# A change to a kernel

A Trainium2 kernel in Tile for eight cores. Each change is traced through the code before it is run; then its result is given, and at the end why.

## The inputs

From the reference program:

~~~python
kernel_name = 'mk_macaron_d1_jaxref_r8_72aaf0'
_drawn_inputs = setup_float32
def setup_float32(seed: int=0):
    np.random.seed(seed)
    _w = jnp.asarray
    def _L0_attn_setup():
        import jax, jax.numpy as jnp
        import numpy as np
        N_HEADS = 16
        ROPE_BASE = 10000.0
        def _rope(x):
            B, L, H, Dh = x.shape
            half = Dh // 2
            inv_freq = 1.0 / ROPE_BASE ** (jnp.arange(0, half, dtype=jnp.float32) / half)
            ang = jnp.arange(L, dtype=jnp.float32)[:, None] * inv_freq[None, :]
            cos = jnp.concatenate([jnp.cos(ang), jnp.cos(ang)], axis=-1).astype(x.dtype)
            sin = jnp.concatenate([jnp.sin(ang), jnp.sin(ang)], axis=-1).astype(x.dtype)
            cos = cos[None, :, None, :]
            sin = sin[None, :, None, :]
            x1, x2 = (x[..., :half], x[..., half:])
            rot = jnp.concatenate([-x2, x1], axis=-1)
            return x * cos + rot * sin
        key = jax.random.key(0)
        k1, k2, k3 = jax.random.split(key, 3)
        B, L, D = (2, 256, 128)
        x = jax.random.normal(k1, (B, L, D), dtype=jnp.float32)
        w_qkv = jax.random.normal(k2, (3 * D, D), dtype=jnp.float32) * D ** (-0.5)
        w_out = jax.random.normal(k3, (D, D), dtype=jnp.float32) * D ** (-0.5)
        return {'x': x, 'w_qkv': w_qkv, 'w_out': w_out}
    _L0_attn_in = _L0_attn_setup()
    def _L0_ffn_setup():
        import jax, jax.numpy as jnp
        import numpy as np
        B, S, D, E, F = (2, 256, 128, 14, 256)
        key = jax.random.key(0)
        k = jax.random.split(key, 4)
        h = jax.random.normal(k[0], (B, S, D), dtype=jnp.float32)
        router_w = jax.random.normal(k[1], (D, E), dtype=jnp.float32) * 0.02
        w1 = jax.random.uniform(k[2], (E, D, F), dtype=jnp.float32, minval=-1.0, maxval=1.0) * float(np.sqrt(6.0 / D))
        w2 = jax.random.uniform(k[3], (E, F, D), dtype=jnp.float32, minval=-1.0, maxval=1.0) * float(np.sqrt(6.0 / F))
        b1 = jnp.zeros((E, F), dtype=jnp.float32)
        b2 = jnp.zeros((E, D), dtype=jnp.float32)
        return {'h': h, 'router_w': router_w, 'w1': w1, 'b1': b1, 'w2': w2, 'b2': b2}
    _L0_ffn_in = _L0_ffn_setup()
    _d = {'L0_attn_x': _L0_attn_in['x'], 'L0_attn_w_qkv': _L0_attn_in['w_qkv'], 'L0_attn_w_out': _L0_attn_in['w_out'], 'L0_ffn_router_w': _L0_ffn_in['router_w'], 'L0_ffn_w1': _L0_ffn_in['w1'], 'L0_ffn_b1': _L0_ffn_in['b1'], 'L0_ffn_w2': _L0_ffn_in['w2'], 'L0_ffn_b2': _L0_ffn_in['b2']}
    _x0 = _d['L0_attn_x']
    _d['L0_attn_x'] = jax.random.normal(jax.random.fold_in(jax.random.key(0), 1), (4, 1024, 128), dtype=_x0.dtype)
    del _x0
    return _d
def setup_float32(seed=0):
    import zlib
    import numpy as np
    out = dict(_drawn_inputs(seed))
    spreads = {'L0_ffn_b1': (0.0, 0.711), 'L0_ffn_b2': (0.0, 0.684)}
    factors = {}
    for name, (base, spread) in spreads.items():
        noise = np.random.default_rng([zlib.crc32(name.encode()), seed]).standard_normal(out[name].shape)
        drawn = base * np.exp(spread * noise) if base else spread * noise
        out[name] = jnp.asarray(drawn.astype(out[name].dtype))
    for name, factor in factors.items():
        out[name] = (out[name] * factor).astype(out[name].dtype)
    return out
def setup_inputs():
    return {k: jnp.asarray(v).astype(jnp.bfloat16) for k, v in setup_float32(0).items()}
~~~

## The kernel

This version passes the check below.

~~~python
from contextlib import nullcontext
from functools import partial
import numpy as np
import ml_dtypes
import concourse.tile as tile
from concourse import mybir
import concourse.bass as bass
from concourse.libnrt import (
    PhysicalAddress,
    get_dma_mask_from_physical,
    logical_to_physical_core_id,
)
BF = mybir.dt.bfloat16
F32 = mybir.dt.float32
U32 = mybir.dt.uint32
AF = mybir.ActivationFunctionType
OP = mybir.AluOpType
ENG = mybir.EngineType
NE = 14
SCALE = 8.0 ** -0.5
SAFE = 64.0
def input_shard_spec():
    return {"L0_attn_x": (("core_a", "core_b"), "hbm", None)}
def _tables():
    p = np.arange(128)
    d = p % 8
    inv = 1.0 / 10000.0 ** (np.arange(4, dtype=np.float32) / 4.0)
    ang = np.arange(1024, dtype=np.float32)[:, None] * inv[None, :].astype(np.float32)
    perm = (4 * np.arange(128)[None, :] + np.arange(4)[:, None]).reshape(-1)
    perm = np.concatenate([perm, 512 + perm])
    c, s = np.cos(ang)[perm], np.sin(ang)[perm]
    cos = c[:, d % 4].T
    sin = s[:, d % 4].T
    tab = np.zeros((2, 128, 1024), np.float32)
    for h in range(2):
        tab[h, :, :512] = cos[:, h * 512 : h * 512 + 512]
        tab[h, :, 512:] = sin[:, h * 512 : h * 512 + 512]
    cf = np.zeros((128, 176), np.float32)
    cf[:, :14] = np.arange(14)[None, :]
    cf[:, 160:] = p[:, None] // 8 == np.arange(16)[None, :]
    cf[:, 18:22] = -0.5
    cf[:, 22] = np.e
    cf[:, 32:160] = np.eye(128)
    cb = np.eye(128).astype(np.float32)
    sel = np.zeros((NE, NE, 128), np.float32)
    for e in range(NE):
        sel[e, e, :] = 1.0
    bf = ml_dtypes.bfloat16
    blk = p[:, None] // 8 == p[None, :] // 8
    blob = np.concatenate([cf.view(bf), cb.astype(bf), blk.astype(bf)], axis=1)
    return tab.astype(bf), blob, sel.astype(bf)
def kernel(tc, ins, outs):
    nc = tc.nc
    x_in, out = ins["L0_attn_x"], outs[0]
    tab_np, cb_np, sel_np = _tables()
    tab_d = nc.inline_tensor(tab_np, name="rope_tab")
    cb_d = nc.inline_tensor(cb_np, name="const_bf16")
    sel_d = nc.inline_tensor(sel_np, name="const_sel")
    pid = nc.sync.partition_id()
    with (
        tc.sbuf_pool(name="const", bufs=1) as cp,
        tc.sbuf_pool(name="work", bufs=2) as wp,
        tc.sbuf_pool(name="probs", bufs=8) as prp,
        tc.psum_pool(name="ps", bufs=1) as pp,
    ):
        x0 = cp.tile([128, 4, 128], BF, name="x0")
        nc.sync.dma_start(out=x0[:], in_=x_in[0].rearrange("(p t) d -> p t d", t=4))
        cblob = cp.tile([128, 608], BF, name="cblob")
        nc.scalar.dma_start(out=cblob[:], in_=cb_d[:, :])
        w1 = cp.tile([128, NE, 256], BF, name="w1")
        nc.sync.dma_start(out=w1[:], in_=ins["L0_ffn_w1"][:, :, :].rearrange("e d f -> d e f"))
        rw = cp.tile([128, NE], BF, name="rw")
        nc.scalar.dma_start(out=rw[:], in_=ins["L0_ffn_router_w"][:, :])
        sel = cp.tile([NE, NE, 128], BF, name="sel")
        nc.scalar.dma_start(out=sel[:], in_=sel_d[:, :, :])
        bias = cp.tile([NE, 384], BF, name="bias")
        wq = cp.tile([128, 4, 128], BF, name="wq")
        nc.scalar.dma_start(
            out=wq[:, :3], in_=ins["L0_attn_w_qkv"][:, :].rearrange("(c p) d -> p c d", p=128)
        )
        nc.scalar.dma_start(out=wq[:, 3], in_=ins["L0_attn_w_out"][:, :])
        w2 = cp.tile([128, NE, 2, 128], BF, name="w2")
        nc.sync.dma_start(
            out=w2[:], in_=ins["L0_ffn_w2"][:, :, :].rearrange("e (p c) d -> p e c d", c=2)
        )
        tab = cp.tile([128, 1024], BF, name="tab")
        nc.sync.dma_start(
            out=tab[:], in_=tab_d[bass.ds(pid % 2, 1), :, :].rearrange("o p f -> p (o f)")
        )
        cf = cblob[:, :352].bitcast(F32)
        ident = cblob[:, 352:480]
        blk = cblob[:, 480:]
        identf = cf[:, 32:160]
        iota = cf[:, :NE]
        neghalf = cf[:, 18:22]
        w1v = w1[:].rearrange("d e (f c) -> d e c f", c=2)
        b1v = bias[:, :256].rearrange("e (f c) -> e c f", c=2)
        b2v = bias[:, 256:]
        warm = cp.tile([128, 512], BF, name="warm")
        nc.vector.memset(warm[:], 0.0)
        def keep_warm(k, tag="acc", bufs=1):
            pz = pp.tile([128, 512], F32, tag=tag, name="pz", bufs=bufs)
            for _ in range(k):
                nc.tensor.matmul(pz[:], warm[:, :128], warm[:], start=True, stop=True)
        vaug = cp.tile([128, 8, 4, 4, 32], BF, name="vaug")
        vflat = vaug[:].rearrange("p k i (w jj) c -> p k (i w) jj c", jj=2)
        nc.gpsimd.memset(vaug[:, :4], 0.0)
        nc.vector.memset(vaug[:, 4:], 0.0)
        nc.gpsimd.dma_start(out=bias[:, :256], in_=ins["L0_ffn_b1"][:, :])
        nc.gpsimd.dma_start(out=bias[:, 256:], in_=ins["L0_ffn_b2"][:, :])
        wT = cp.tile([128, 6, 128], BF, name="wT")
        def prep_weights():
            pw = pp.tile([128, 4, 128], BF, tag="o", name="pw")
            for c in range(4):
                nc.tensor.transpose(pw[:, c], wq[:, c], ident)
            nc.scalar.copy(wT[:, :4], pw[:])
            for c in range(2):
                src = wT[:, c].rearrange("p (h t u) -> p h t u", t=2, u=4)
                dst = wT[:, 4 + c].rearrange("p (h t u) -> p h t u", t=2, u=4)
                nc.gpsimd.tensor_scalar(dst[:, :, 0], src[:, :, 1], -1.0, 1.0, op0=OP.mult, op1=OP.mult)
                nc.gpsimd.tensor_copy(dst[:, :, 1], src[:, :, 0])
        relaxed = [False]
        lastpow = [None]
        busy = set()
        def layernorm(xs, T):
            st = wp.tile([128, T, 6], F32, tag=f"st{T}", name="st")
            mv = wp.tile([128, T, 2], F32, tag=f"mv{T}", name="mv")
            for t in range(T):
                nc.vector.bn_stats(st[:, t], xs[:, t])
            for t in range(T):
                nc.vector.bn_aggr(mv[:, t], st[:, t])
            ve = wp.tile([128, T], F32, tag=f"ve{T}", name="ve")
            nc.vector.tensor_scalar(ve[:], mv[:, :, 1], 1e-5, None, op0=OP.add)
            rs = wp.tile([128, T], F32, tag=f"rs{T}", name="rs")
            lastpow[0] = nc.gpsimd.tensor_tensor(rs[:], ve[:], neghalf[:, :T], op=OP.pow)
            yield
            if relaxed[0]:
                yield
            h = wp.tile([128, T, 128], BF, tag=f"h{T}", name="h")
            for t in range(T):
                nc.vector.tensor_scalar(
                    h[:, t], xs[:, t], mv[:, t, 0:1], rs[:, t : t + 1], op0=OP.subtract, op1=OP.mult
                )
            return h
        def transposed(h, T, key):
            ps = pp.tile([128, T, 128], BF, tag="m", name="psT")
            for t in range(T):
                nc.tensor.transpose(ps[:, t], h[:, t], ident)
            hT = wp.tile([128, T * 128], BF, tag=f"hT{key}", name="hT", bufs=4)
            nc.vector.tensor_copy(hT[:], ps[:].rearrange("p t n -> p (t n)"))
            return hT
        def front(xs, T, use_act):
            n = T * 128
            h = yield from layernorm(xs, T)
            yield
            hT = transposed(h, T, f"f{T}")
            yield
            lg = pp.tile([128, T, 16], F32, tag="m", name="lg")
            for t in range(T):
                nc.tensor.matmul(lg[:, t, :NE], hT[:, t * 128 : t * 128 + 128], rw[:], start=True, stop=True)
            ls = wp.tile([128, T, NE], F32, tag=f"ls{T}", name="ls")
            mx = wp.tile([128, T, 8], F32, tag=f"mx{T}", name="mx")
            ix = wp.tile([128, T, 8], U32, tag=f"ix{T}", name="ix")
            oh = wp.tile([128, T, NE], BF, tag=f"oh{T}", name="oh")
            for t in range(T):
                nc.vector.max(mx[:, t], lg[:, t, :NE])
            for t in range(T):
                nc.vector.max_index(ix[:, t], mx[:, t], lg[:, t, :NE])
            ixf = wp.tile([128, T], F32, tag=f"ixf{T}", name="ixf")
            nc.vector.tensor_copy(ixf[:], ix[:, :, 0])
            for t in range(T):
                nc.vector.tensor_scalar(oh[:, t], iota, ixf[:, t : t + 1], None, op0=OP.is_equal)
            nc.vector.tensor_copy(ls[:], lg[:, :, :NE])
            yield
            if relaxed[0]:
                yield
            po = pp.tile([NE, n], BF, tag="m", name="po")
            for t in range(T):
                nc.tensor.transpose(po[:, t * 128 : t * 128 + 128], oh[:, t], ident)
            ohT = wp.tile([NE, n], BF, tag=f"ohT{T}", name="ohT", bufs=4)
            nc.vector.tensor_copy(ohT[:], po[:])
            yield
            sh = wp.tile([128, T, NE], F32, tag=f"sh{T}", name="sh")
            nc.gpsimd.tensor_tensor(
                sh[:], ls[:], mx[:, :, 0:1].to_broadcast([128, T, NE]), op=OP.subtract
            )
            ex = wp.tile([128, T, NE], F32, tag=f"ex{T}", name="ex", bufs=4)
            if use_act:
                nc.scalar.activation(ex[:], sh[:], AF.Exp)
            else:
                nc.gpsimd.tensor_tensor(
                    ex[:], cf[:, 22:23].unsqueeze(1).to_broadcast([128, T, NE]), sh[:], op=OP.pow
                )
            return hT[:], ohT[:], ex
        def gate(ex, T):
            sm = wp.tile([128, T], F32, tag=f"sm{T}", name="sm", bufs=4)
            nc.vector.reduce_sum(sm[:], ex[:], axis=mybir.AxisListType.X)
            gw = wp.tile([128, T], F32, tag=f"gw{T}", name="gw", bufs=4)
            nc.vector.reciprocal(gw[:], sm[:])
            nc.vector.tensor_scalar(gw[:], gw[:], 0.5, None, op0=OP.mult)
            return gw
        def masks_by_dma(M, ohT, T):
            n = T * 128
            dr = tc.dram_tile([NE, n], BF)
            nc.sync.dma_start(out=dr[:, :], in_=ohT)
            nc.sync.dma_start(out=M, in_=dr.unsqueeze(0).to_broadcast([128, NE, n]))
        def hidden(T, tag):
            busy.add(tag)
            return pp.tile([128, 2, T * 128], F32, tag=tag, name="hid")
        def masks(T):
            return wp.tile([128, NE, T * 128], BF, tag=f"M{T}", name="M")
        def moe_up(T, hT, ohT, M, hid, per, lead=2, pool=0):
            n = T * 128
            xm = wp.tile([128, NE, n], BF, tag=f"xm{T}", name="xm")
            chunks = [range(e0, min(e0 + per, NE)) for e0 in range(0, NE, per)]
            def prepare(es):
                ee = slice(es[0], es[-1] + 1)
                eng = nc.gpsimd if es[0] < pool * per else nc.vector
                eng.tensor_tensor(
                    xm[:, ee], M[:, ee], hT.unsqueeze(1).to_broadcast([128, len(es), n]), op=OP.mult
                )
            def up(es):
                for e in es:
                    for c in range(2):
                        nc.tensor.matmul(
                            hid[:, c], w1v[:, e, c], xm[:, e], start=(e == 0 and c == 0), stop=False,
                            skip_group_check=True,
                        )
            for k in range(min(lead, len(chunks))):
                prepare(chunks[k])
            for k in range(len(chunks)):
                yield 1
                if k + lead < len(chunks):
                    prepare(chunks[k + lead])
                up(chunks[k])
                if T == 1:
                    yield
            yield
            for c in range(2):
                nc.tensor.matmul(hid[:, c], b1v[:, c], ohT, start=False, stop=(c == 1), skip_group_check=True)
        def up_by_pe(T, cuts, hT, ohT, M, hid):
            n = T * 128
            xm = wp.tile([128, NE, n], BF, tag=f"xm{T}", name="xm")
            last = len(cuts) - 2
            def mask(k):
                e0, e1 = cuts[k], cuts[k + 1]
                pm = pp.tile([128, 4, n], F32, tag="S", name="pm", bufs=2)
                for e in range(e0, e1):
                    nc.tensor.matmul(pm[:, e - e0], sel[:, e], ohT, start=True, stop=True)
                nc.scalar.copy(M[:, e0:e1], pm[:, : e1 - e0])
            def mul(k):
                ee = slice(cuts[k], cuts[k + 1])
                nc.vector.tensor_tensor(
                    xm[:, ee], M[:, ee], hT.unsqueeze(1).to_broadcast([128, cuts[k + 1] - cuts[k], n]), op=OP.mult
                )
            def up(k):
                for e in range(cuts[k], cuts[k + 1]):
                    for c in range(2):
                        nc.tensor.matmul(
                            hid[:, c], w1v[:, e, c], xm[:, e], start=(e == 0 and c == 0), stop=False,
                            skip_group_check=True,
                        )
            mask(0)
            mask(1)
            yield
            mul(0)
            yield
            for k in range(last + 1):
                if k + 2 <= last:
                    mask(k + 2)
                if k == 0:
                    yield
                up(k)
                if k < last:
                    mul(k + 1)
                    yield
            for c in range(2):
                nc.tensor.matmul(hid[:, c], b1v[:, c], ohT, start=False, stop=(c == 1), skip_group_check=True)
        def up_aside(hT, ohT, M, hid):
            xm = wp.tile([128, NE, 128], BF, tag="xm1", name="xm")
            cuts = [0, 4, 8, 12, 14]
            for k in range(5):
                if k < 4:
                    e0, e1 = cuts[k], cuts[k + 1]
                    pm = pp.tile([128, 4, 128], F32, tag="m", name="pm")
                    for e in range(e0, e1):
                        nc.tensor.matmul(pm[:, e - e0], sel[:, e], ohT, start=True, stop=True)
                    nc.vector.tensor_copy(M[:, e0:e1], pm[:, : e1 - e0])
                    nc.vector.tensor_tensor(
                        xm[:, e0:e1], M[:, e0:e1], hT.unsqueeze(1).to_broadcast([128, e1 - e0, 128]), op=OP.mult
                    )
                if k > 0:
                    for e in range(cuts[k - 1], cuts[k]):
                        for c in range(2):
                            nc.tensor.matmul(
                                hid[:, c], w1v[:, e, c], xm[:, e], start=(e == 0 and c == 0), stop=False,
                                skip_group_check=True,
                            )
                if k < 4:
                    yield 1
            for c in range(2):
                nc.tensor.matmul(hid[:, c], b1v[:, c], ohT, start=False, stop=(c == 1), skip_group_check=True)
        def moe_gelu(hid, T):
            g = wp.tile([128, 2, T * 128], BF, tag=f"g{T}", name="g")
            nc.scalar.activation(g[:], hid[:], AF.Gelu)
            busy.discard("hid")
            return g
        def moe_down(xs, T, res, ohTs, exs, M, g, on_act, pool=(), tag="o", bufs=1, step=None, gws=None, after=None):
            n = T * 128
            per = T // len(ohTs)
            def bias2():
                for u, ohT in enumerate(ohTs):
                    s = slice(u * per * 128, (u + 1) * per * 128)
                    a = (ohT, b2v) if T == 1 else (b2v, ohT)
                    nc.tensor.matmul(po2[:, s], *a, start=False, stop=True, skip_group_check=True)
            def gates():
                gs = gws or [gate(ex, per) for ex in exs]
                return [gs[t // per][:, t % per : t % per + 1] for t in range(T)]
            gm = wp.tile([128, NE, 2, n], BF, tag=f"gm{T}", name="gm")
            po2 = pp.tile([128, n], F32, tag=tag, name="po2", bufs=bufs)
            busy.add("o")
            step = step or (2 if T == 2 else 4)
            chunks = [range(e0, min(e0 + step, NE)) for e0 in range(0, NE, step)]
            def masked(es):
                ee, ne = slice(es[0], es[-1] + 1), len(es)
                eng = nc.gpsimd if es[0] // step in pool else nc.vector
                eng.tensor_tensor(
                    gm[:, ee],
                    M[:, ee].unsqueeze(2).to_broadcast([128, ne, 2, n]),
                    g[:].unsqueeze(1).to_broadcast([128, ne, 2, n]),
                    op=OP.mult,
                )
            masked(chunks[0])
            with tc.issue_after(after[0].ins) if after else nullcontext():
                for k in pool:
                    masked(chunks[k])
            for k, es in enumerate(chunks):
                yield 1
                if k + 1 < len(chunks) and k + 1 not in pool:
                    masked(chunks[k + 1])
                for e in es:
                    for c in range(2):
                        first = e == 0 and c == 0
                        if T == 1:
                            nc.tensor.matmul(po2[:], gm[:, e, c], w2[:, e, c], start=first, stop=False, skip_group_check=True)
                        else:
                            nc.tensor.matmul(po2[:], w2[:, e, c], gm[:, e, c], start=first, stop=False, skip_group_check=True)
            gw = gates()
            bias2()
            if T == 1:
                nc.vector.scalar_tensor_tensor(
                    res[:, 0], po2[:], gw[0], xs[:, 0], op0=OP.mult, op1=OP.add
                )
                busy.discard("o")
                return
            yield
            oT = wp.tile([128, n], BF, tag=f"oT{T}", name="oT")
            if on_act:
                nc.scalar.copy(oT[:], po2[:])
            else:
                nc.vector.tensor_copy(oT[:], po2[:])
            busy.discard("o")
            yield
            pb = pp.tile([128, T, 128], BF, tag="m", name="pb")
            for t in range(T):
                nc.tensor.transpose(pb[:, t], oT[:, t * 128 : t * 128 + 128], ident)
            for t in range(T):
                nc.vector.scalar_tensor_tensor(
                    res[:, t], pb[:, t], gw[t], xs[:, t], op0=OP.mult, op1=OP.add
                )
        def run(g):
            while True:
                try:
                    next(g)
                except StopIteration as s:
                    return s.value
        x1 = cp.tile([128, 4, 128], F32, name="x1")
        qm = cp.tile([128, 16, 512], BF, name="qm")
        kvo = [cp.tile([128, 512], BF, name=f"kvo{g}") for g in range(2)]
        kvr = [cp.tile([128, 512], BF, name=f"kvr{g}") for g in range(2)]
        qs = {}
        def qkv(g):
            ts = slice(2 * g, 2 * g + 2)
            h2 = yield from layernorm(x1[:, ts], 2)
            yield
            hT = transposed(h2, 2, "a")
            yield
            tags = [dict(tag="S", bufs=2)] * 2 if g == 0 else [dict(tag="hid"), dict(tag="o")]
            pq = pp.tile([128, 2, 256], F32, name="pq", **tags[0])
            pr = pp.tile([128, 2, 256], F32, name="pr", **tags[1])
            for rot, t in ((4, pr), (0, pq)):
                for c in range(2):
                    nc.tensor.matmul(t[:, c], wT[:, (1 - c) + rot], hT[:], start=True, stop=True)
            pv = pp.tile([128, 2, 128], F32, tag="m", name="pv")
            for t in range(2):
                nc.tensor.matmul(pv[:, t], hT[:, t * 128 : t * 128 + 128], wT[:, 2], start=True, stop=True)
            rot = pr
            if g == 0:
                rot = wp.tile([128, 2, 256], BF, tag="rot", name="rot", bufs=1)
                nc.scalar.copy(rot[:], pr[:])
            nc.scalar.copy(kvo[g][:, 256:], pv[:].rearrange("p t d -> p (t d)"))
            yield
            s = slice(g * 256, g * 256 + 256)
            cos, sin = tab[:, s], tab[:, 512 + g * 256 : 768 + g * 256]
            a = wp.tile([128, 2, 256], BF, tag="ra", name="ra")
            b = wp.tile([128, 2, 256], BF, tag="rb", name="rb")
            nc.vector.tensor_tensor(a[:], pq[:], cos.unsqueeze(1).to_broadcast([128, 2, 256]), op=OP.mult)
            nc.vector.tensor_tensor(b[:], rot[:], sin.unsqueeze(1).to_broadcast([128, 2, 256]), op=OP.mult)
            nc.vector.tensor_tensor(kvo[g][:, :256], a[:, 0], b[:, 0], op=OP.add)
            q = wp.tile([128, 256], BF, tag="q", name="q")
            nc.vector.tensor_tensor(q[:], a[:, 1], b[:, 1], op=OP.add)
            qs[g] = q
            def separate(j):
                for h in range(j, 16, 4):
                    nc.vector.tensor_scalar(qm[:, h, s], q[:], cf[:, 160 + h : 161 + h], None, op0=OP.mult)
            separate(0)
            expand_v(kvo[g], 2 * g)
            exchange(g)
            expand_v(kvr[g], 2 * g + 1)
            for j in range(1, 4):
                yield
                separate(j)
        def expand_v(src, slot):
            v = src[:, 256:].rearrange("p (t iw jj d) -> p t iw jj d", t=2, iw=8, jj=2)
            for jj in range(2):
                nc.gpsimd.tensor_copy(
                    vflat[:, 2 * slot : 2 * slot + 2, :, jj, 16 * jj : 16 * jj + 8], v[:, :, :, jj]
                )
        def phys(logical):
            return PhysicalAddress.from_phys(logical_to_physical_core_id(logical))
        def hop(arm, rank):
            base = arm.logical - arm.logical % 8
            dst = phys(base + rank)
            return dst, get_dma_mask_from_physical(arm.pa.phys, dst.phys)
        def exchange(g):
            with tc.collective(
                replica_groups=[list(range(8))], shared_outs=[kvr[g][:]], sems=1, stream=f"x{g}"
            ) as cc:
                (rs,) = cc.sems
                for arm in tc.SwitchCoreId([ENG.Pool], n=128):
                    dst, mask = hop(arm, arm.logical % 8 ^ 1)
                    cc.remote_dma(
                        kvr[g][:], kvo[g][:], remote_sem=rs, pid=dst.pnc, routing_id=dst.rid,
                        dma_engine_mask=mask,
                    )
                    cc.wait_inc(rs, mask.bit_count(), acquire=[kvr[g][:]])
        def both(main, side):
            side = list(side)
            for _ in main:
                for g in list(side):
                    try:
                        next(g)
                    except StopIteration:
                        side.remove(g)
            return side
        def alternate(*gens):
            both(gens[0], gens[1:])
            for g in gens[1:]:
                run(g)
        class Result:
            def __init__(self, g):
                self.g, self.v = g, None
            def __iter__(self):
                self.v = yield from self.g
        def dummy(func):
            d = wp.tile([128, 1], F32, tag="dummy", name="dummy")
            nc.scalar.activation(d[:], cf[:, 22:23], func)
        order = tc.manual_schedule(engines={ENG.PE, ENG.Activation, ENG.DVE})
        order.__enter__()
        ts = [slice(0, 2), slice(2, 4)]
        dummy(AF.Gelu)
        keep_warm(9)
        fr = [Result(front(x0[:, ts[g]], 2, False)) for g in range(2)]
        f0, f1 = (iter(f) for f in fr)
        next(f0)
        next(f1)
        for jj in range(2):
            nc.vector.memset(vflat[:, :, :, jj, 16 * jj + 8 : 16 * jj + 9], 1.0)
        next(f0)
        next(f0)
        keep_warm(3)
        next(f1)
        next(f0)
        keep_warm(1)
        next(f1)
        keep_warm(2)
        next(f0)
        run(f0)
        hT0, ohT0, ex0 = fr[0].v
        M0, M1 = masks(2), masks(2)
        hid0 = hidden(2, "hid")
        keep_warm(2)
        next(f1)
        i0 = up_by_pe(2, [0, 2, 4, 8, 12, 14], hT0, ohT0, M0, hid0)
        next(i0)
        next(i0)
        keep_warm(3)
        next(f1)
        run(f1)
        masks_by_dma(M1[:], fr[1].v[1], 2)
        next(i0)
        keep_warm(1)
        run(i0)
        hT1, ohT1, ex1 = fr[1].v
        g0 = moe_gelu(hid0, 2)
        prep_weights()
        d0 = moe_down(x0[:, ts[0]], 2, x1[:, ts[0]], [ohT0], [ex0], M0, g0, True, pool=(6,))
        next(d0)
        hid1 = hidden(2, "acc")
        i1 = moe_up(2, hT1, ohT1, M1[:], hid1, 2, lead=3, pool=3)
        next(i1)
        for _ in range(8):
            next(d0)
        first = qkv(0)
        next(i1)
        run(d0)
        next(first)
        for _ in range(3):
            next(i1)
        next(first)
        run(i1)
        g1 = moe_gelu(hid1, 2)
        next(first)
        def second():
            yield from moe_down(x0[:, ts[1]], 2, x1[:, ts[1]], [ohT1], [ex1], M1, g1, False, pool=(5, 6))
            yield from qkv(1)
        sec = second()
        next(sec)
        next(first)
        dummy(AF.Exp)
        keep_warm(6)
        next(first)
        x2 = cp.tile([128, 4, 128], F32, name="x2")
        xo = cp.tile([128, 4, 128], BF, name="xo")
        kts = []
        for g in range(2):
            for src in (kvo[g], kvr[g]):
                kts += [src[:, :128], src[:, 128:256]]
        side = []
        crowded = [False]
        latest = [None]
        def attention():
            pend = []
            accs = {}
            for t0, T, keys, key_acc, off, done in phases:
                QB = T * 128
                nk = 512 // QB
                qs = slice(t0 * 128, t0 * 128 + QB)
                for k0 in range(keys[0], keys[1], nk):
                    for j in range(4):
                        pts = []
                        for ih in range(2):
                            sp = pp.tile([128, 2, nk, QB], F32, tag="S", name="sp", bufs=2)
                            for kk in range(nk):
                                for i2 in range(2):
                                    i = ih * 2 + i2
                                    r = slice(32 * i, 32 * i + 32) if crowded[0] else slice(0, 128)
                                    nc.tensor.matmul(
                                        sp[:, i2, kk], kts[k0 + kk][r], qm[r, 4 * i + j, qs],
                                        start=True, stop=True,
                                    )
                            pt = prp.tile([128, 2, nk, QB], BF, tag="pt", name="pt")
                            latest[0] = nc.scalar.activation(pt[:], sp[:], AF.Exp, scale=SCALE)
                            pts.append(pt)
                            if ih == 0:
                                yield
                        if len(pend) == 2 or not crowded[0]:
                            while pend:
                                pend.pop(0)()
                        fresh = key_acc not in accs
                        if fresh:
                            accs[key_acc] = pp.tile([128, 2, QB], F32, tag="acc", name="acc")
                        a = accs[key_acc][:, :, off : off + QB]
                        end = done if k0 + nk == keys[1] and j == 3 else None
                        pend.append(partial(weigh, a, pts, k0, j, nk, fresh, t0, T, end))
                        yield
            for p in pend:
                p()
        def weigh(acc, pts, k0, j, nk, fresh, t0, T, done):
            for kk in range(nk):
                for i in range(4):
                    r = slice(32 * i, 32 * i + 32)
                    nc.tensor.matmul(
                        acc[r, j // 2], vaug[:, k0 + kk, i, j], pts[i // 2][:, i % 2, kk],
                        start=fresh and kk == 0, stop=done is not None and kk == nk - 1,
                        skip_group_check=True,
                    )
            if done is not None:
                of = wp.tile([128, 2, T * 128], F32, tag=f"of{T}", name="of")
                nc.vector.tensor_copy(of[:], acc)
                side.append(chain(normalise(of, t0, T), done))
        def normalise(of, t0, T):
            yield
            while not settled:
                yield
            pt_ = pp.tile([128, T, 2, 128], F32, tag="m", name="ptT")
            for t in range(T):
                for w in range(2):
                    nc.tensor.transpose(pt_[:, t, w], of[:, w, t * 128 : t * 128 + 128], identf)
            rc = wp.tile([128, T, 2, 8], F32, tag=f"rc{T}", name="rc")
            nc.vector.reciprocal(rc[:], pt_[:].rearrange("p t w (h c) -> p t w h c", c=16)[:, :, :, :, 8])
            ot = wp.tile([128, T, 128], BF, tag=f"ot{T}", name="ot")
            for t in range(T):
                pt5 = pt_[:, t].rearrange("p w (i jj c) -> p w i jj c", i=4, jj=2)
                o5 = ot[:, t].rearrange("p (i w jj d) -> p i w jj d", i=4, w=2, jj=2)
                rc5 = rc[:, t].rearrange("p w (i jj) -> p w i jj", jj=2)
                for w in range(2):
                    nc.vector.tensor_tensor(
                        o5[:, :, w], pt5[:, w, :, :, :8],
                        rc5[:, w].unsqueeze(3).to_broadcast([128, 4, 2, 8]), op=OP.mult,
                    )
            yield
            pa = pp.tile([128, T, 128], BF, tag="m", name="pa")
            for t in range(T):
                nc.tensor.transpose(pa[:, t], ot[:, t], ident)
            at = wp.tile([128, T, 128], BF, tag=f"at{T}", name="at")
            nc.vector.tensor_copy(at[:], pa[:])
            yield
            pj = pp.tile([128, T, 128], F32, tag="m", name="pj")
            for t in range(T):
                nc.tensor.matmul(pj[:, t], at[:, t], wT[:, 3], start=True, stop=True)
            nc.vector.tensor_tensor(x2[:, t0 : t0 + T], pj[:], x1[:, t0 : t0 + T], op=OP.add)
            if t0 < 2:
                nc.vector.copy_predicated(x2[:, t0], unsafe[:].to_broadcast([128, 128]), x2s[:, t0])
        class Early:
            M = hid = None
            ohTs, gws = [None, None], [None, None]
            def tile(self, t):
                hT, ohT, ex = yield from front(x2[:, t : t + 1], 1, True)
                self.ohTs[t] = ohT
                if self.M is None:
                    self.M, self.hid = masks(2), hidden(2, "hid")
                s = slice(t * 128, t * 128 + 128)
                masks_by_dma(self.M[:, :, s], ohT, 1)
                for _ in range(3):
                    yield
                self.gws[t] = gate(ex, 1)
                for _ in range(4):
                    yield
                yield from moe_up(1, hT, ohT, self.M[:, :, s], self.hid[:, :, s], 4)
        bound = cp.tile([128, 6], F32, name="bound")
        unsafe = cp.tile([128, 1], U32, name="unsafe")
        x2s = cp.tile([128, 4, 128], F32, name="x2s")
        ones = cp.tile([128, 128], BF, name="ones")
        nc.gpsimd.memset(x2s[:], 0.0)
        nc.gpsimd.memset(ones[:], 1.0)
        def squares(*srcs):
            sq = wp.tile([128, 2, 256], BF, tag="sq", name="sq", bufs=3)
            for n, src in enumerate(srcs):
                nc.gpsimd.tensor_tensor(sq[:, n], src, src, op=OP.mult)
            return sq[:, : len(srcs)]
        def largest(sq, cols):
            n = sq.shape[1]
            ps = pp.tile([128, 2, 256], F32, tag="m", name="psn")
            mm = nc.tensor.matmul(
                ps[:, :n].rearrange("p n c -> p (n c)"), blk, sq.rearrange("p n c -> p (n c)"),
                start=True, stop=True,
            )
            return mm, nc.vector.reduce_max(cols, ps[:, :n], axis=mybir.AxisListType.X)
        def guard():
            while 0 not in qs:
                yield
            qk0 = squares(qs[0][:], kvo[0][:, :256])
            r0 = squares(kvr[0][:, :256])
            for _ in range(6):
                yield
            largest(qk0, bound[:, 0:2])
            yield
            largest(r0, bound[:, 2:3])
            while 1 not in qs:
                yield
            qk1 = squares(qs[1][:], kvo[1][:, :256])
            r1 = squares(kvr[1][:, :256])
            for _ in range(4):
                yield
            near = [*largest(qk1, bound[:, 3:5]), latest[0]]
            for eng, inst in zip((ENG.PE, ENG.DVE, ENG.Activation), near):
                with tc.issue_after(inst.ins):
                    tc.mark_branch_hint_location("exact", hint=0, engines=[eng])
            yield
            yield
            largest(r1, bound[:, 5:6])
            yield
            m = wp.tile([128, 2], F32, tag="m2", name="m2")
            nc.vector.tensor_tensor(m[:, 0:1], bound[:, 0:1], bound[:, 3:4], op=OP.max)
            nc.vector.tensor_tensor(m[:, 1:2], bound[:, 1:2], bound[:, 2:3], op=OP.max)
            for c in (4, 5):
                nc.vector.tensor_tensor(m[:, 1:2], m[:, 1:2], bound[:, c : c + 1], op=OP.max)
            nc.vector.tensor_tensor(m[:, 0:1], m[:, 0:1], m[:, 1:2], op=OP.mult)
            ok = wp.tile([128, 1], BF, tag="ok", name="ok")
            nc.vector.tensor_scalar(ok[:], m[:, 0:1], (SAFE / SCALE) ** 2, None, op0=OP.is_le)
            yield
            yield
            pc = pp.tile([128, 1], F32, tag="m", name="pc")
            nc.tensor.matmul(pc[:], ones[:], ok[:], start=True, stop=True)
            nc.vector.tensor_scalar(unsafe[:], pc[:], 127.5, None, op0=OP.is_lt)
            yield
            yield
            yield
            flag = nc.values_load(
                unsafe[0:1, 0:1], engines=[ENG.PE, ENG.Activation, ENG.DVE], min_val=0, max_val=1
            )
            yield
            with tc.If(flag, label="exact"):
                exact()
            settled.append(True)
        settled = []
        qmf = qm[:].rearrange("p h n -> p (h n)")
        def exact():
            sp = pp.tile([128, 4, 256], F32, tag="S", name="spx", bufs=2)
            pT = pp.tile([128, 8, 128], BF, tag="S", name="pTx", bufs=2)
            po = pp.tile([128, 64, 8], F32, tag="m", name="pox")
            pr = wp.tile([128, 8, 128], BF, tag="prx", name="prx", bufs=1)
            pc = wp.tile([128, 8, 128], BF, tag="pcx", name="pcx", bufs=1)
            vx = wp.tile([128, 8, 128], BF, tag="vx", name="vx", bufs=1)
            mx = wp.tile([128, 2], F32, tag="mxx", name="mxx", bufs=1)
            sums = wp.tile([128, 2, 64], F32, tag="sumx", name="sumx", bufs=1)
            o = wp.tile([128, 64, 8], BF, tag="ox", name="ox", bufs=1)
            at = wp.tile([128, 128], BF, tag="atx", name="atx", bufs=1)
            spf, prf = (a[:].rearrange("p n c -> p (n c)") for a in (sp, pr))
            vx4 = vx[:].rearrange("p k (a jj d) -> p k a jj d", jj=2, d=8)
            pof, of = (a[:].rearrange("p n c -> p (n c)") for a in (po, o))
            te, ve, ac = nc.tensor, nc.vector, nc.scalar
            with tc.tile_critical(sync_engine=ENG.DVE, name="exact"):
                sem = tc.alloc_semaphore("exact", fresh=True)
                done = 0
                def step(eng, base, *insts):
                    nonlocal done
                    eng.wait_ge(sem, base + done)
                    for inst in insts[:-1]:
                        inst()
                    insts[-1]().then_inc(sem, 1)
                    done += 1
                step(ve, 0, *[
                    partial(ve.tensor_copy, vx4[:, :, :, jj], vflat[:, :, :, jj, 16 * jj : 16 * jj + 8])
                    for jj in range(2)
                ])
                with nc.Fori(0, 64, 1, engines=[ENG.PE, ENG.Activation, ENG.DVE]) as i:
                    h, t = i % 16, i // 16
                    b = i * 7
                    step(te, b, *[
                        partial(
                            te.matmul, sp[:, k], qmf[:, bass.ds(h * 512 + t * 128, 128)], src[:, :256],
                            start=True, stop=True,
                        )
                        for k, src in enumerate((kvo[0], kvr[0], kvo[1], kvr[1]))
                    ])
                    step(ve, b, partial(ve.reduce_max, mx[:, 0:1], spf, axis=mybir.AxisListType.X))
                    step(ve, b, partial(ve.tensor_scalar, mx[:, 1:2], mx[:, 0:1], -SCALE, None, op0=OP.mult))
                    step(ac, b, partial(
                        ac.activation, prf, spf, AF.Exp, bias=mx[:, 1:2], scale=SCALE,
                        accum_out=sums[:, 0, bass.ds(i, 1)],
                    ))
                    step(te, b, *[partial(te.transpose, pT[:, k], pr[:, k], ident) for k in range(8)])
                    step(ve, b, partial(ve.tensor_copy, pc[:], pT[:]))
                    step(te, b, *[
                        partial(
                            te.matmul, pof[:, bass.ds(i * 8, 8)], pc[:, k], vx[:, k, bass.ds(h * 8, 8)],
                            start=k == 0, stop=k == 7,
                        )
                        for k in range(8)
                    ])
                done = 1 + 64 * 7
                step(ve, 0, partial(ve.reciprocal, sums[:, 1], sums[:, 0]))
                step(ve, 0, partial(
                    ve.tensor_tensor, o[:], po[:], sums[:, 1].unsqueeze(2).to_broadcast([128, 64, 8]), op=OP.mult
                ))
                for t in range(4):
                    step(te, 0, partial(te.transpose, pT[:, 0], of[:, t * 128 : t * 128 + 128], ident))
                    step(ve, 0, partial(ve.tensor_copy, at[:], pT[:, 0]))
                    step(te, 0, partial(te.matmul, sp[:, 0, :128], at[:], wT[:, 3], start=True, stop=True))
                    step(ve, 0, partial(ve.tensor_tensor, x2s[:, t], sp[:, 0, :128], x1[:, t], op=OP.add))
                step(ve, 0, partial(ve.tensor_copy, x1[:, 2:4], x2s[:, 2:4]))
                step(ve, 0, partial(ve.memset, qm[:, :, 256:], 0.0))
                for jj in range(2):
                    step(ve, 0, partial(ve.memset, vflat[:, :, :, jj, 16 * jj : 16 * jj + 8], 0.0))
        early = Early()
        third = {}
        def third_up():
            hT, ohT, ex = yield from front(x2[:, 2:3], 1, True)
            M = masks(1)
            hid = hidden(1, "o")
            yield from up_aside(hT, ohT, M, hid)
            third.update(hid=hid, M=M, ohT=ohT, gw=gate(ex, 1))
        def others(leftover):
            g = moe_gelu(early.hid, 2)
            yield
            yield from leftover
            g3 = moe_gelu(third["hid"], 1)
            third["down"] = moe_down(
                x2[:, 2:3], 1, xo[:, 2:3], [third["ohT"]], None, third["M"], g3, False, pool=range(1, 7), step=2,
                gws=[third["gw"]], after=lastpow,
            )
            yield from moe_down(
                x2[:, 0:2], 2, xo[:, 0:2], early.ohTs, None, early.M, g, True, pool=(12, 13), tag="acc", step=1,
                gws=early.gws,
            )
        def last():
            hT, ohT, ex = yield from front(x2[:, 3:4], 1, False)
            M, hid = masks(1), hidden(1, "hid")
            yield from up_by_pe(1, [0, 4, 8, 12, 14], hT, ohT, M, hid)
            gw = gate(ex, 1)
            g = moe_gelu(hid, 1)
            yield
            yield from moe_down(
                x2[:, 3:4], 1, xo[:, 3:4], [ohT], None, M, g, False, pool=(3,), tag="S", bufs=2, gws=[gw]
            )
        def chain(*gens):
            for g in gens:
                yield from g
        allx = [cp.tile([128, 7, 256], BF, name=f"allx{p}") for p in range(2)]
        outv = out[:, :, :].rearrange("b (h p t) d -> p (b h) (t d)", h=2, t=4)
        def gather(p):
            xof = xo[:, 2 * p : 2 * p + 2].rearrange("p t d -> p (t d)")
            cols = slice(256 * p, 256 * p + 256)
            with tc.collective(
                replica_groups=[list(range(8))], shared_outs=[allx[p][:]], sems=1, stream=f"gather{p}"
            ) as cc:
                (rs,) = cc.sems
                for arm in tc.SwitchCoreId([ENG.Pool], n=128):
                    rank = arm.logical % 8
                    if rank != 0:
                        dst, mask = hop(arm, 0)
                        cc.remote_dma(
                            allx[p][:, rank - 1], xof, remote_sem=rs, pid=dst.pnc, routing_id=dst.rid,
                            dma_engine_mask=mask,
                        )
                    else:
                        cc.wait_entry_barrier(synchronizes=[])
                        base = arm.logical
                        tot = 0
                        for r in range(1, 8):
                            tot += get_dma_mask_from_physical(phys(base + r).phys, arm.pa.phys).bit_count()
                        cc.wait_inc(rs, tot, acquire=[allx[p][:]])
            if p == 0:
                nc.gpsimd.dma_start(out=outv[:, 0, cols], in_=xof)
                nc.gpsimd.dma_start(out=outv[:, 1:8, cols], in_=allx[p][:])
            else:
                nc.sync.dma_start(out=outv[:, 0, cols], in_=xof)
                nc.sync.dma_start(out=outv[:, 1:5, cols], in_=allx[p][:, :4])
                nc.scalar.dma_start(out=outv[:, 5:8, cols], in_=allx[p][:, 4:])
        relaxed[0] = True
        def blank():
            for p in range(2):
                nc.vector.memset(allx[p][:], 0.0)
                yield
        phases = [
            (0, 2, (0, 4), "a", 0, None),
            (0, 1, (4, 8), "a", 0, early.tile(0)),
            (1, 1, (4, 8), "a", 128, early.tile(1)),
            (2, 1, (0, 8), "b", 0, third_up()),
            (3, 1, (0, 8), "c", 0, last()),
        ]
        side += [first, sec, chain(guard(), blank())]
        weight = {}
        for _ in attention():
            total = 0
            for g in list(side):
                w = weight.get(id(g), 0)
                if total + w <= 1:
                    total += w
                    try:
                        weight[id(g)] = next(g) or 0
                    except StopIteration:
                        side.remove(g)
            crowded[0] = total >= 1
        relaxed[0] = False
        end = side.pop()
        fill = others(chain(*side))
        steps = "E E E EE TE ET EET T ET E ET E ET E EE . . E T".split()
        warmth = [1, 2, 1, 1, 1, 1, 1, 1]
        for n, _ in enumerate(end):
            if n < len(warmth):
                keep_warm(warmth[n], "S", 2)
            for c in steps[n] if n < len(steps) else "E":
                if c != ".":
                    next(fill if c == "E" else third["down"], None)
        run(fill)
        run(third["down"])
        order.__exit__(None, None, None)
        gather(0)
        gather(1)
~~~

## The check

Each version is built for the chip and then run in the instruction-level simulator with its race detector on. The run must end, and the outputs must be finite and agree with the reference within bounds. A version can fail by a data race, a semaphore race, a deadlock, NaN or inf, wrong values, a read of memory that it has not written, or a refusal by the build. The simulator fills memory that was never written with NaN and refuses most reads of bytes that still belong to an earlier tile. Tile gives a tile its slot at its first write; tiles of one tag take their slots in the order in which the code first writes them, while other ready work may be reordered; a deadlock over slots is found when the kernel is built. The race detector takes semaphore waits and drains, with what follows from them, as order. Queue order serves between TensorE's matmuls and transposes, except in the row-tile case below; on another engine it does not order a compute instruction's write after an earlier compute instruction's read, whatever the distance. It also counts as data races, when nothing orders them, two engines on one PSUM bank and 32-partition quadrant, reads included; two matmuls from different row tiles of one tiling mode into one bank and quadrant; and two Pool instructions in which different Q7 cores both read or both write the same 16 partitions, the cores being counted from each operand's start partition. A wait on an engine's compute instruction covers its earlier compute instructions. Most reads of SBUF or PSUM bytes last written under another tensor's name are refused, padding included.

## Change 1, to the kernel above

~~~diff
--- before.py
+++ after.py
@@ -121,6 +121,7 @@
                 nc.gpsimd.tensor_copy(dst[:, :, 1], src[:, :, 0])
         relaxed = [False]
         lastpow = [None]
+        ended = []
         busy = set()
         def layernorm(xs, T):
             st = wp.tile([128, T, 6], F32, tag=f"st{T}", name="st")
@@ -209,7 +210,7 @@
             return pp.tile([128, 2, T * 128], F32, tag=tag, name="hid")
         def masks(T):
             return wp.tile([128, NE, T * 128], BF, tag=f"M{T}", name="M")
-        def moe_up(T, hT, ohT, M, hid, per, lead=2, pool=0):
+        def moe_up(T, hT, ohT, M, hid, per, lead=2, pool=0, late=False):
             n = T * 128
             xm = wp.tile([128, NE, n], BF, tag=f"xm{T}", name="xm")
             chunks = [range(e0, min(e0 + per, NE)) for e0 in range(0, NE, per)]
@@ -228,12 +229,14 @@
                         )
             for k in range(min(lead, len(chunks))):
                 prepare(chunks[k])
+            while late and not ended:
+                yield
             for k in range(len(chunks)):
                 yield 1
                 if k + lead < len(chunks):
                     prepare(chunks[k + lead])
                 up(chunks[k])
-                if T == 1:
+                if T == 1 and not late:
                     yield
             yield
             for c in range(2):
@@ -274,30 +277,6 @@
                 if k < last:
                     mul(k + 1)
                     yield
-            for c in range(2):
-                nc.tensor.matmul(hid[:, c], b1v[:, c], ohT, start=False, stop=(c == 1), skip_group_check=True)
-        def up_aside(hT, ohT, M, hid):
-            xm = wp.tile([128, NE, 128], BF, tag="xm1", name="xm")
-            cuts = [0, 4, 8, 12, 14]
-            for k in range(5):
-                if k < 4:
-                    e0, e1 = cuts[k], cuts[k + 1]
-                    pm = pp.tile([128, 4, 128], F32, tag="m", name="pm")
-                    for e in range(e0, e1):
-                        nc.tensor.matmul(pm[:, e - e0], sel[:, e], ohT, start=True, stop=True)
-                    nc.vector.tensor_copy(M[:, e0:e1], pm[:, : e1 - e0])
-                    nc.vector.tensor_tensor(
-                        xm[:, e0:e1], M[:, e0:e1], hT.unsqueeze(1).to_broadcast([128, e1 - e0, 128]), op=OP.mult
-                    )
-                if k > 0:
-                    for e in range(cuts[k - 1], cuts[k]):
-                        for c in range(2):
-                            nc.tensor.matmul(
-                                hid[:, c], w1v[:, e, c], xm[:, e], start=(e == 0 and c == 0), stop=False,
-                                skip_group_check=True,
-                            )
-                if k < 4:
-                    yield 1
             for c in range(2):
                 nc.tensor.matmul(hid[:, c], b1v[:, c], ohT, start=False, stop=(c == 1), skip_group_check=True)
         def moe_gelu(hid, T):
@@ -779,20 +758,24 @@
         def third_up():
             hT, ohT, ex = yield from front(x2[:, 2:3], 1, True)
             M = masks(1)
+            masks_by_dma(M[:], ohT, 1)
+            gw = gate(ex, 1)
+            for _ in range(4):
+                yield
             hid = hidden(1, "o")
-            yield from up_aside(hT, ohT, M, hid)
-            third.update(hid=hid, M=M, ohT=ohT, gw=gate(ex, 1))
-        def others(leftover):
-            g = moe_gelu(early.hid, 2)
-            yield
-            yield from leftover
-            g3 = moe_gelu(third["hid"], 1)
-            third["down"] = moe_down(
-                x2[:, 2:3], 1, xo[:, 2:3], [third["ohT"]], None, third["M"], g3, False, pool=range(1, 7), step=2,
+            third.update(hid=hid, M=M, ohT=ohT, gw=gw)
+            yield from moe_up(1, hT, ohT, M[:], hid, 4, lead=4, late=True)
+        def third_down():
+            g = moe_gelu(third["hid"], 1)
+            yield from moe_down(
+                x2[:, 2:3], 1, xo[:, 2:3], [third["ohT"]], None, third["M"], g, False, pool=range(1, 7), step=2,
                 gws=[third["gw"]], after=lastpow,
             )
+        def early_down():
+            g = moe_gelu(early.hid, 2)
+            yield
             yield from moe_down(
-                x2[:, 0:2], 2, xo[:, 0:2], early.ohTs, None, early.M, g, True, pool=(12, 13), tag="acc", step=1,
+                x2[:, 0:2], 2, xo[:, 0:2], early.ohTs, None, early.M, g, True, pool=(4, 5), tag="acc", step=1,
                 gws=early.gws,
             )
         def last():
@@ -841,9 +824,10 @@
                 nc.scalar.dma_start(out=outv[:, 5:8, cols], in_=allx[p][:, 4:])
         relaxed[0] = True
         def blank():
-            for p in range(2):
-                nc.vector.memset(allx[p][:], 0.0)
-                yield
+            with tc.issue_after(lastpow[0].ins):
+                for p in range(2):
+                    nc.gpsimd.memset(allx[p][:], 0.0)
+            yield
         phases = [
             (0, 2, (0, 4), "a", 0, None),
             (0, 1, (4, 8), "a", 0, early.tile(0)),
@@ -866,17 +850,18 @@
             crowded[0] = total >= 1
         relaxed[0] = False
         end = side.pop()
-        fill = others(chain(*side))
-        steps = "E E E EE TE ET EET T ET E ET E ET E EE . . E T".split()
-        warmth = [1, 2, 1, 1, 1, 1, 1, 1]
+        ended.append(True)
+        fill = dict(E=early_down(), T=third_down(), L=chain(*side))
+        steps = "EL LLE LLE EET EEE ET EET T ET E ET E ET E E . . . T".split()
+        warmth = [0, 0, 1, 1, 1, 1, 1, 1]
         for n, _ in enumerate(end):
             if n < len(warmth):
                 keep_warm(warmth[n], "S", 2)
             for c in steps[n] if n < len(steps) else "E":
                 if c != ".":
-                    next(fill if c == "E" else third["down"], None)
-        run(fill)
-        run(third["down"])
+                    next(fill[c], None)
+        for g in fill.values():
+            run(g)
         order.__exit__(None, None, None)
         gather(0)
         gather(1)
~~~

### Trace

1. Hunks in order.
 - `ended = []`: a Python flag list.
 - `moe_up(..., late=False)`: new parameter; `while late and not ended: yield` after the preparing multiplies; the second yield per chunk is dropped when late. Touches `xm1` (bufs 2) and `hid`.
 - `up_aside` removed: PE mask matmuls, PSUM tag `m`, and vector copies into M.
 - `third_up`: M comes by DMA through a DRAM tile, gate is early, four yields, hid on PSUM tag `o` (bufs 1), then `moe_up(1, ..., 4, lead=4, late=True)`.
 - `third_down` and `early_down` replace `others`; `early_down` has `pool=(4, 5)`.
 - `blank`: two memsets of `allx` move to Pool under `issue_after(lastpow[0].ins)`.
 - Tail: `ended.append(True)`, `fill` with three generators E, T, L, new `steps` and `warmth`.

2. M of the third tile. `masks_by_dma(M[:], ohT, 1)` writes `[128, 14, 128]` from a `[14, 128]` DRAM tile broadcast over partitions, the shape `M1` has. The readers are `prepare` and later `masked`, both after it in code. M has a writer before its first read, and Tile supplies the waits. This closes.

3. `xm1`, two slots. First writes run early tile 0, early tile 1, third, last. Third's `xm` takes tile 0's slot and is held until its `up` calls; last's takes tile 1's. Neither needs a third slot, provided third's matmuls do not wait on last's multiplies. They read only their own `xm`, and in the tail's steps they are traced ahead of last's multiplies, so this likely closes.

4. `allx` memsets on Pool: SBUF, bf16, legal there, each tile written once and before `gather`. The issue edge is to an earlier Pool instruction, since `lastpow[0]` is set by layernorm calls already traced. No fault here.

5. `early_down` with `pool=(4, 5)`, step 1, T=2: chunks 0 to 13. The loop skips `masked(chunks[k + 1])` when k+1 is 4 or 5, and `for k in pool` emits both. Every gm chunk has a writer before its matmul.

6. Is the third tile's up projection finished before T starts? This needs the position of `third_up` when attention ends. Its chain is appended when the last `weigh` of phase (2, 1, (0, 8)) runs. That `weigh` is put in `pend` at that phase's last iteration, so it is popped at the earliest in the first iteration of the phase for tile 3, before that iteration's second yield. That phase has 2 values of k0 x 4 j x 2 = 16 yields. The chain thus gets nexts at yields 2 to 16, at most 15.

7. Count nexts of `chain(normalise, third_up)`, with `settled` true and `relaxed[0]` true.
 - 1: first yield.
 - 2: after `ptT`.
 - 3: after `pa`.
 - 4: `pj`, then layernorm's first yield.
 - 5: relaxed yield.
 - 6: `h`, front's yield.
 - 7: transposed.
 - 8: `lg` block.
 - 9: relaxed yield.
 - 10: `po`, `ohT`.
 - 11 to 14: exponent, masks_by_dma, gate and the four yields.
 - 15: `prepare` of all chunks, then `while late and not ended: yield`.
 
 At best it is parked in that while, and it cannot be past it because `ended.append(True)` comes after the loop. If crowding delays the pop, it is further back.

8. After `ended`, chunks are [0..3], [4..7], [8..11], [12, 13]; lead=4 leaves no preparation in the loop. Nexts of L, from the best park and with no earlier leftover in `chain(*side)`:
 - L1: while ends, `yield 1` at k=0.
 - L2: `up` of chunk 0, `yield 1` at k=1.
 - L3: `up` of chunk 1, yield.
 - L4: `up` of chunk 2, yield at k=3.
 - L5: `up` of chunk 3; `if T == 1 and not late` is false; the plain `yield` after the loop.
 - L6: the bias matmuls, `nc.tensor.matmul(hid[:, c], b1v[:, c], ohT, ..., stop=(c == 1))`.

9. Supply of L in `"EL LLE LLE EET EEE ET EET T ..."`: 1 + 2 + 2 = 5 before the first T, at step 3. No later step has an L. The sixth comes only from `for g in fill.values(): run(g)`, in the order E, T, L, so after the whole of T. A question is whether `end` could stop before step 3: last's normalise, front and up_by_pe alone yield many more than four times, so no.

10. What step 3 traces: `third_down` emits `moe_gelu(third["hid"], 1)` on a hid without its b1 term. Since `b1` has spread 0.711, that value alone would be wrong. Then the second T, at step 5, emits the first matmul into `po2 = pp.tile([128, n], F32, tag=tag, name="po2", bufs=bufs)`, tag `o`, bufs 1.

11. Slot order for tag `o`. `hid` holds the only slot from `up(0)`. Its release depends on all its accessors, including the two bias matmuls of L6. `po2` gets its slot at its first write, a PE matmul traced before L6. The region is under `tc.manual_schedule(engines={ENG.PE, ENG.Activation, ENG.DVE})`, so PE keeps code order: the `po2` matmul stands ahead of the bias matmuls. The `po2` matmul waits for release of `hid`; that release waits for matmuls behind it on the same queue. It is a cycle, and nothing in the printed lines breaks it: `third_up` has no other caller of its generator, and `keep_warm` uses tag `S`.

12. Could the count be rescued by the start state? Fewer nexts during attention, or a leftover ahead in the chain, only move the bias later, and more than 15 nexts cannot occur. So the shortage of one L is certain at least in this form. Early tile 1 enters a phase earlier, with up to 31 nexts against 27 to finish, so `early_down` probably sees its hid complete; this does not alter the finding.

13. Ranking. The missing b1 term would be a wrong value, yet the slot cycle on tag `o` is met first, when the kernel is built, and on every schedule because PE order is fixed. A build-time deadlock is the forecast.

Verdict before the run: it deadlocks (chance of passing: 6 in 100).

### Result

The version deadlocked.

~~~text
concourse.bass_interp.DeadlockException: Deadlock detected!
Tile po2_2737 (needed by I-2765, InstMatmult from kernel.py::324) is waiting for a slot of tag 'o' of pool 'ps' (bufs=1); all of that tag's slots are held by hid_2637.
If the tiles on a line above must be live at the same time, raise bufs= for their tag or give some of them another tag.
Core 0, ins I-2766, InstMatmult from kernel.py::324 deadlocked waiting for instruction I-2765, InstMatmult from kernel.py::324 to start in instruction I-2766
Core 0, ins I-2767, InstMatmult from kernel.py::324 deadlocked waiting for instruction I-2766, InstMatmult from kernel.py::324 to start in instruction I-2767
Core 0, ins I-2770, InstMatmult from kernel.py::161 deadlocked waiting for instruction I-2768, InstMatmult from kernel.py::324 to start in instruction I-2770
Core 0, ins I-2775, InstMax from kernel.py::167 deadlocked waiting for instruction I-2770, InstMatmult from kernel.py::161 to complete in instruction I-2775
Core 0, ins I-2776, InstMaxIndex from kernel.py::169 deadlocked waiting for instruction I-2775, InstMax from kernel.py::167 to complete in instruction I-2776
Core 0, ins I-2778, InstTensorCopy from kernel.py::171 deadlocked waiting for instruction I-2776, InstMaxIndex from kernel.py::169 to complete in instruction I-2778
Core 0, ins I-2779, InstTensorScalarPtr from kernel.py::173 deadlocked waiting for instruction I-2778, InstTensorCopy from kernel.py::171 to complete in instruction I-2779
Core 0, ins I-2780, InstTensorCopy from kernel.py::174 deadlocked waiting for instruction I-2779, InstTensorScalarPtr from kernel.py::173 to start in instruction I-2780
Core 0, ins I-2780, InstTensorCopy from kernel.py::174 deadlocked waiting for instruction I-2776,
~~~

## Trying a fix

Steps 8 to 11 found it: L6 holds the b1 matmuls of the third tile, only five L come before T, and `po2_2737` (I-2765, line 324) needs the one slot of tag `o` that `hid_2637` keeps until those matmuls. The repair must finish L before T's Gelu, however far back it parked.

~~~diff
--- before.py
+++ after.py
@@ -767,4 +767,5 @@
             yield from moe_up(1, hT, ohT, M[:], hid, 4, lead=4, late=True)
         def third_down():
+            run(fill["L"])
             g = moe_gelu(third["hid"], 1)
             yield from moe_down(
~~~

`fill` exists when T is first advanced, and `ended` is set, so `run` terminates; on an exhausted generator it returns at once. The b1 matmuls then precede Gelu, which precedes `po2`, and `hid` can free tag `o`. E needs 18 advances and T needs 8; both are supplied. The remaining risk is something the deadlock hid: the Pool memsets of `allx`, or slots of `xm1` and `M1`, though counted uses fit two slots. Chance of passing: 80 in 100.

The patched version passed the check.

The pass confirms the order of `run(fill["L"])` before the third tile's Gelu; the patched version was not run on a chip. It cures the fault and gives up only the spacing of what L has left when T starts. How many steps that was, the run does not show. `early_down` has no such guard: `moe_gelu(early.hid, 2)` still relies on both early tiles having ended during attention.

## Why change 1 failed

Tag `o` has one slot, and Tile frees it only after all accessors of the tile that holds it. Under `manual_schedule` the PE keeps code order, so a last access that stands behind the next tile's first write on the PE can never come. In the original kernel `yield from leftover` ran the third tile to its end before `third["down"]` existed, which kept these lines in order without any count.

On a chip. The build stops while the instructions are being ordered, so no program exists and nothing reaches a chip.

The trace in hindsight. The verdict was right. Steps 8, 9 and 11 decided it.

Step 2 is false in "the shape `M1` has": M is [128, 14, 128], while `M1` comes from `masks(2)` and is [128, 14, 256]. The verdict does not rest on it.

Step 12 is too strong in "Fewer nexts during attention" that "only move the bias later": after 14 nexts the first L would run the preparation and leave the `while` at once, and the bias would still come at the sixth L. No count makes it come sooner, so the verdict is not touched.

The patched version runs L to its end whatever it has left, so its pass does not settle where the third tile had parked. It does bear out step 12's "probably" on early tile 1, whose `hid` is read at the first E, which the patch leaves where it was. The second fault of step 10, a `moe_gelu` without the b1 term, is absent from the patched version; in the failing one it was not run.

To carry over. When a hand-written step string replaces a call that ran a generator to its end, count the `next` calls the generator needs to reach its last access of a one-slot tile, and compare them with the steps given before the next tile of that tag is written.
